# A change to a kernel

A Trainium2 kernel in raw Bass. Each change is traced through the code before it is run; then its result is given, and at the end why.

## The inputs

From the reference program:

~~~python
kernel_name = 'mk_vit_tower_cls_d2_tok_img768_r4_31c7b2'
~~~

The reference program's inputs, by name, type and shape:

~~~text
x: float32 [32, 3, 128, 128]
cls_tok: float32 [1, 1, 192]
L0_tok_a1_n1g: float32 [147]
L0_tok_a1_n1b: float32 [147]
L0_tok_a1_kqvw: float32 [147, 192]
L0_tok_a1_kqvb: float32 [192]
L0_tok_a1_projw: float32 [64, 64]
L0_tok_a1_projb: float32 [64]
L0_tok_a1_n2g: float32 [64]
L0_tok_a1_n2b: float32 [64]
L0_tok_a1_w1: float32 [64, 64]
L0_tok_a1_b1: float32 [64]
L0_tok_a1_w2: float32 [64, 64]
L0_tok_a1_b2: float32 [64]
L0_tok_a1_w: float32 [32, 64]
L0_tok_a2_n1g: float32 [576]
L0_tok_a2_n1b: float32 [576]
L0_tok_a2_kqvw: float32 [576, 192]
L0_tok_a2_kqvb: float32 [192]
L0_tok_a2_projw: float32 [64, 64]
L0_tok_a2_projb: float32 [64]
L0_tok_a2_n2g: float32 [64]
L0_tok_a2_n2b: float32 [64]
L0_tok_a2_w1: float32 [64, 64]
L0_tok_a2_b1: float32 [64]
L0_tok_a2_w2: float32 [64, 64]
L0_tok_a2_b2: float32 [64]
L0_tok_a2_w: float32 [32, 64]
L0_tok_proj_w: float32 [576, 192]
L0_tok_proj_b: float32 [192]
L0_attn_QW_w: float32 [192, 192]
L0_attn_QW_b: float32 [192]
L0_attn_KW_w: float32 [192, 192]
L0_attn_KW_b: float32 [192]
L0_attn_VW_w: float32 [192, 192]
L0_attn_VW_b: float32 [192]
L0_attn_OW_w: float32 [192, 192]
L0_attn_OW_b: float32 [192]
L0_ffn_ln1_g: float32 [192]
L0_ffn_ln1_b: float32 [192]
L0_ffn_qkv_w: float32 [576, 192]
L0_ffn_proj_w: float32 [192, 192]
L0_ffn_proj_b: float32 [192]
L0_ffn_ln2_g: float32 [192]
L0_ffn_ln2_b: float32 [192]
L0_ffn_gate_w: float32 [8, 192]
L0_ffn_gate_b: float32 [8]
L0_ffn_w1: float32 [8, 768, 192]
L0_ffn_b1: float32 [8, 768]
L0_ffn_w2: float32 [8, 192, 768]
L0_ffn_b2: float32 [8, 192]
L1_attn_A_w1: float32 [192, 384]
L1_attn_A_b1: float32 [384]
L1_attn_A_w2: float32 [384, 16]
L1_attn_A_b2: float32 [16]
L1_attn_B_w1: float32 [192, 384]
L1_attn_B_b1: float32 [384]
L1_attn_B_w2: float32 [384, 16]
L1_attn_B_b2: float32 [16]
L1_attn_C_w1: float32 [192, 384]
L1_attn_C_b1: float32 [384]
L1_attn_C_w2: float32 [384, 16]
L1_attn_C_b2: float32 [16]
L1_attn_d_w1: float32 [192, 192]
L1_attn_d_b1: float32 [192]
L1_attn_d_w2: float32 [192, 192]
L1_attn_d_b2: float32 [192]
L1_attn_D_param: float32 [192]
L1_attn_log_dt: float32 [192]
L1_ffn_Wg: float32 [8, 192]
L1_ffn_bg: float32 [8]
L1_ffn_W1: float32 [8, 469, 192]
L1_ffn_W2: float32 [8, 469, 192]
L1_ffn_W3: float32 [8, 192, 469]
~~~

## The kernel

This version passes the check below. Parts that the changes do not touch are left out, as marked.

~~~python
from contextlib import ExitStack
import concourse.bass as bass
from concourse import mybir
from concourse.alu_op_type import AluOpType as ALU
ACT = mybir.ActivationFunctionType
F32 = mybir.dt.float32
I32, U32 = mybir.dt.int32, mybir.dt.uint32
AX_X = mybir.AxisListType.X
PARTS = 128
BANK = 512
IMAGES, CHANNELS, SIDE = 32, 3, 128
EMB, FEATS = 64, 32
# ... lines 13 to 15 left out
def spread(ap, axis, n):
    shape = list(ap.shape)
    return ap.unsqueeze(axis).broadcast_to(shape[:axis] + [n] + shape[axis:])
def wait(eng, sem, n):
    if not isinstance(n, int) or n > 0:
        eng.wait_ge(sem, n)
class Stage:
    def __init__(self, nc, ctx, name):
        self.nc, self.ctx, self.name = nc, ctx, name
    def sbuf(self, name, shape, dtype=F32):
        return self.ctx.enter_context(self.nc.sbuf_tensor(f"{self.name}_{name}", shape, dtype))
    def psum(self):
        return self.ctx.enter_context(self.nc.psum_tensor(f"{self.name}_psum", [PARTS, 8 * BANK], F32))
    def sem(self, name):
        return self.nc.alloc_semaphore(name=f"{self.name}_{name}")
# ... lines 31 to 35 left out
class Later:
    KT = [(0, 128), (128, 128), (256, 128), (384, 128), (512, 65)]
    TAPS, DIM_IN = 9, 576
    def __init__(self, nc, ctx, src, w, pw, pb):
        self.nc, self.src, self.w, self.pw, self.pb = nc, src, w, pw, pb
        st = Stage(nc, ctx, "a2w")
        self.ident = st.sbuf("ident", [PARTS, PARTS])
# ... lines 43 to 50 left out
        self.X = [st.sbuf(f"X{p}", [PARTS, 4, self.DIM_IN]) for p in range(2)]
# ... lines 52 to 56 left out
        self.g2, self.n2b, self.b1r = (st.sbuf(n, [PARTS, 1]) for n in ("g2", "n2b", "b1r"))
# ... lines 58 to 72 left out
    def load(self, sp, step):
        w = self.w
        if step == 0:
            sp.wait_ge(self.s_clear, 7)
            for odd in range(2):
                p0, count = EMB * odd, self.TAPS // 2 + 1 - odd
# ... lines 79 to 84 left out
        elif step == 1:
            for half in range(2):
                p0 = EMB * half
# ... lines 88 to 93 left out
        else:
# ... lines 95 to 97 left out
            for odd in range(2):
                p0, count = EMB * odd, self.TAPS // 2 + 1 - odd
# ... lines 100 to 147 left out
def patches(nc, name, image, rows_c, dst, w, later):
    quads, tiles, steps = 2, 8, IMAGES
    KERN, MAIN, REM, SLOT = 147, 126, 21, 32
# ... lines 151 to 156 left out
    with ExitStack() as ctx:
        st = Stage(nc, ctx, name)
        ps = st.psum()
        ident = later.ident
        W = st.sbuf("W", [PARTS, COLS])
# ... lines 162 to 165 left out
        b1 = st.sbuf("b1", [PARTS, 1])
        b2 = st.sbuf("b2", [PARTS, EMB])
        mhalf = st.sbuf("mhalf", [PARTS, 8])
        epst = st.sbuf("eps", [PARTS, 8])
# ... lines 170 to 176 stand in the diff
            return each * (i - p + 2) // 2 if isinstance(i, int) else (i - p) * (each // 2) + each
        SPANS = ((2, 33), (0, 35), (0, 35), (0, 34))
        def copy(eng, i, p):
            eng.dma_start(dram(rows_c, i * IMG + 2 * LINE, [(SIDE, CHANNELS), (LINE, SIDE), (1, SIDE)]),
                          dram(image, i * (CHANNELS * SIDE * SIDE), [(SIDE * SIDE, CHANNELS), (SIDE, SIDE), (1, SIDE)])).then_inc(s["copied%d" % p], 16)
        def load(eng, i, p):
            wait(eng, s["norm"], i - 1)
            eng.sem_inc(s["load"], 1)
            eng.wait_ge(s["copied%d" % p], twice(16, i, p))
            eng.sem_inc(s["load"], 1)
            for ob, (x0, n) in enumerate(SPANS):
                eng.dma_start(X[p][32 * ob:32 * ob + 32, :, x0:x0 + n],
                              dram(rows_c, i * IMG + 32 * ob - 2 + x0, [(4 * LINE, 32), (SIDE, 21), (1, n)])).then_inc(s["x_in%d" % p], 16)
        with ExitStack() as ctx2:
            s2 = Stage(nc, ctx2, name + "_prep")
            s_w, s_v, s_id, s_ready, s_small, s_clear, s_mask, s_raw, s_gain, s_mean, s_wide, s_kq, s_kqs, s_feat, s_wb, s_b1, s_row, s_gb, s_pad = (
                s2.sem(n) for n in ("w", "v", "id", "ready", "small", "clear", "mask", "raw", "gain", "mean", "wide", "kq", "kqs", "feat", "wb", "b1", "row", "gb", "pad"))
            gb = s2.sbuf("gb", [2, KERN])
# ... lines 195 to 210 left out
            g2 = s2.sbuf("g2", [PARTS, 1])
# ... lines 212 to 216 left out
            def _(sp):
# ... lines 218 to 221 left out
                for ky in range(7):
                    for r in range(4 if ky == 6 else 1):
                        to = Wrem[SLOT * r + 1:SLOT * r + 1 + REM] if ky == 6 else W[REM * ky:REM * ky + REM]
# ... lines 225 to 229 left out
                for half_ in range(2):
                    p0 = EMB * half_
# ... lines 232 to 318 left out
            def _(pe):
# ... lines 320 to 333 left out
                nc.tensor.matmul(main, Call[0:SLOT, 0:MAIN], Wrem[0:SLOT, 0:3 * EMB], start=False, stop=True).then_inc(s_mean, 1)
                nc.tensor.matmul(rem, Crem[0:MAIN, :], W[0:MAIN, 0:3 * EMB], start=False, stop=False)
                nc.tensor.matmul(rem, Crem[0:SLOT, :], Wrem[0:SLOT, 0:3 * EMB], start=False, stop=True).then_inc(s_mean, 1)
# ... lines 337 to 341 left out
                for n, rows in enumerate((MAIN, PARTS)):
                    pe.wait_ge(s_kqs, n + 1)
                    nc.tensor.matmul(ps[0:rows, (5 + n) * BANK:(5 + n) * BANK + 2 * FEATS], WT[:, n, 0:rows], WB[:], start=True, stop=True).then_inc(s_feat, 1)
# ... lines 345 to 352 left out
        R = st.sbuf("R", [PARTS, tiles, SLOT])
# ... lines 354 to 358 left out
        sq = st.sbuf("sq", [PARTS, tiles, 2, EMB])
        xd = st.sbuf("xd", [PARTS, tiles, 2])
        v1 = [st.sbuf(f"v1{p}", [PARTS, tiles, EMB + 1]) for p in range(2)]
# ... lines 362 to 367 stand in the diff
        rden = st.sbuf("rden", [PARTS, 2, 4])
        y = st.sbuf("y", [PARTS, tiles, EMB])
        yb = st.sbuf("yb", [PARTS, tiles, EMB])
# ... lines 371 to 375 left out
        G = st.sbuf("G", [PARTS, tiles // 2, PARTS])
        O = [st.sbuf(f"O{p}", [PARTS, tiles, EMB]) for p in range(2)]
        BDz = later.BDz
# ... lines 379 to 386 stand in the diff
        def windows(p, r0, n):
            return bass.AP(X[p][:].tensor, 35 * r0, [list(X[p][:].ap[0]), [4, tiles], [35, n], [1, 7]])
        def live(i):
            return 0 <= i < steps if isinstance(i, int) else True
# ... lines 391 to 399 left out
        def upto(n):
            return min(n, steps) if isinstance(n, int) else n
        block = ctx.enter_context(nc.Block())
        @block.sync
        def _(sp):
# ... lines 405 to 410 left out
            def store(i, p):
                sp.wait_ge(s["fin"], i + 1)
                sp.sem_inc(s["load"], 1)
# ... lines 414 to 437 left out
        def _(pool):
# ... lines 439 to 449 left out
            nc.gpsimd.affine_select(out=mask[:], in_=mask[:], compare_op=ALU.is_ge, fill=0.0, base=SLOT - 1,
                                    pattern=[[SLOT, 4]], channel_multiplier=-1).then_inc(s["ones"], 1)
# ... lines 452 to 456 left out
            def body(t, p):
                l = t - 3
                if live(t):
# ... lines 460 to 463 left out
                    nc.gpsimd.tensor_tensor(R[:, :, 1:1 + REM].rearrange("p t (a b) -> p t a b", b=7), windows(p, 18, 3),
                                            spread(spread(rstd[:], 2, 3), 3, 7), ALU.mult).then_inc(s["tail"], 1)
                    wait(pool, s["tm0"], t)
                    wait(pool, s["tm1"], t)
                    nc.gpsimd.tensor_tensor(H[:].rearrange("p t (a b) -> p t a b", b=7), windows(p, 0, 18),
                                            spread(spread(rstd[:], 2, 18), 3, 7), ALU.mult).then_inc(s["norm"], 1)
                if live(l):
# ... lines 471 to 474 left out
                    nc.gpsimd.tensor_tensor(yb[:], y[:], spread(b2[:], 1, tiles), ALU.add).then_inc(s["yb"], 1)
                if isinstance(t, int) and t == 4:
                    later.clear(pool)
            schedule(pool, body, 3)
# ... lines 479 to 484 stand in the diff
                for j in range(tiles):
                    nc.vector.bn_stats(stats[:, j, :], window(p, j)).then_inc(s["stat"], 1)
            def aggregate(i):
                dve.wait_ge(s["stat"], tiles * (i + 1))
                wait(dve, s["eps1"], i)
                dve.sem_inc(s["gate"], 1)
                for j in range(tiles):
                    nc.vector.bn_aggr(mv[:, j, :], stats[:, j, :]).then_inc(s["aggr"], 1)
            def exponent(i, q):
                tl = slice(4 * q, 4 * q + 4)
                dve.wait_ge(s["sq%d" % q], i + 1)
                nc.vector.reduce_sum(xd[:, tl, :], sq[:, tl, :, :], axis=AX_X).then_inc(s["xd%d" % q], 1)
                dve.wait_ge(s["xd%d" % q], i + 1)
                wait(dve, s["exp"], i)
                dve.wait_ge(s["v%d" % q], i + 1)
                nc.vector.tensor_tensor(z[:, :, tl, :].rearrange("p a t f -> p t a f"), KQ[q][:, :, 3 * EMB:COLS].rearrange("p t (a f) -> p t a f", a=2),
                                        spread(xd[:, tl, :], 3, FEATS), ALU.subtract).then_inc(s["z%d" % q], 1)
            def keep_kp(i):
                dve.wait_ge(s["kp"], i + 1)
                wait(dve, s["num"], 2 * i)
                nc.vector.tensor_tensor(BD[:], spread(KP, 1, 4), spread(mask[:], 2, EMB + 1), ALU.mult).then_inc(s["kps"], 1)
            def attend(i, p):
                dve.wait_ge(s["num"], 2 * (i + 1))
                for b in range(2):
                    nc.vector.tensor_scalar(den[:, b, :], NUM[b][:, :, EMB], 1e-8 * FEATS, None, ALU.add).then_inc(s["den"], 1)
                dve.wait_ge(s["den"], 2 * (i + 1))
                nc.vector.reciprocal(rden[:], den[:]).then_inc(s["rden"], 1)
# ... lines 512 to 515 left out
                    nc.vector.tensor_tensor(y[:, 4 * b:4 * b + 4, :], NUM[b][:, :, 0:EMB], spread(rden[:, b, :], 2, EMB), ALU.mult).then_inc(s["ymul"], 1)
# ... lines 517 to 524 left out
                dve.sem_inc(s["gate"], 1)
# ... lines 526 to 559 left out
        def _(act):
# ... lines 561 to 566 left out
            def values(i, q, p):
# ... lines 568 to 570 left out
                if isinstance(i, int) and i == 0:
                    act.wait_ge(s["ones"], 3)
                nc.scalar.copy(v1[p][:, tl, 0:EMB], KQ[q][:, :, 2 * EMB:3 * EMB]).then_inc(s["v%d" % q], 1)
            def body(t, p):
                m, k, l, n = t - 1, t - 2, t - 3, t - 4
                if live(n):
                    act.wait_ge(s["m1"], n + 1)
                    wait(act, s["m2"], n)
                    nc.scalar.activation(G[:].rearrange("p t c -> p (t c)"), bank(0, half), ACT.Gelu, bias=b1[:, 0:1]).then_inc(s["gelu"], 1)
                if live(m):
                    values(m, 0, 1 - p)
# ... lines 582 to 595 stand in the diff
                    nc.scalar.copy(yT[:].rearrange("p t c -> p (t c)"), bank(7, half)).then_inc(s["yts"], 1)
                if live(t):
                    for q in range(quads):
                        act.wait_ge(s["tm%d" % q], t + 1)
                        wait(act, s["kq%d" % q], t)
                        nc.scalar.copy(hT[0:MAIN, q, :], ps[0:MAIN, q * BANK:(q + 1) * BANK]).then_inc(s["th%d" % q], 1)
                    act.wait_ge(s["tr"], t + 1)
                    nc.scalar.copy(RQ[:, 0:256], bank(3)[:, 0:256]).then_inc(s["rem"], 1)
                if live(m):
                    act.wait_ge(s["z0"], m + 1)
                    act.wait_ge(s["z1"], m + 1)
                    wait(act, s["kv"], m)
                    wait(act, s["qt"], m)
                    nc.scalar.activation(kpq[:].rearrange("p a t f -> p (a t f)"), z[:].rearrange("p a t f -> p (a t f)"), ACT.Exp).then_inc(s["exp"], 1)
            schedule(act, body, 4)
        @block.tensor
        def _(pe):
            def turn_tail(i):
                pe.wait_ge(s["tail"], i + 1)
                if isinstance(i, int) and i == 0:
                    pe.wait_ge(s["ones"], 4)
                wait(pe, s["z0"], i)
# ... lines 618 to 630 left out
            def add_tails(i, tiles_):
                for q, r in tiles_:
                    last = nc.tensor.matmul(KQ[q][:, r, :], RQ[SLOT * r:SLOT * r + SLOT, PARTS * q:PARTS * q + PARTS],
                                            Wrem[SLOT * r:SLOT * r + SLOT, :], start=True, stop=False)
# ... lines 635 to 639 left out
            def first_half(i):
                pe.wait_ge(s["rem"], i + 1)
                wait(pe, s["z0"], i)
                wait(pe, s["z1"], i)
# ... lines 644 to 650 left out
                add_mains(i, ((0, 1), (0, 3))).then_inc(s["kq0"], 1)
            def last_mains(i):
                add_mains(i, ((1, 2), (1, 0))).then_inc(s["kq1"], 1)
            def keys_values(i, p):
# ... lines 655 to 662 stand in the diff
                for q in range(quads):
                    last = nc.tensor.transpose(bank(7)[:, 256 + PARTS * q:256 + PARTS * q + PARTS],
                                               kpq[:, 1, 4 * q:4 * q + 4, :].rearrange("p t f -> p (t f)"), ident[:])
                last.then_inc(s["qt"], 1)
            def project_keys(i):
                pe.wait_ge(s["kvs"], i + 1)
                nc.tensor.matmul(KP, kvT[:].rearrange("p r f -> p (r f)"), projw1[:], start=True, stop=True).then_inc(s["kp"], 1)
            def numerators(i):
                pe.wait_ge(s["kps"], i + 1)
                pe.wait_ge(s["rq"], i + 1)
                wait(pe, s["yts"], i)
                for q in range(quads):
                    nc.tensor.matmul(NUM[q].rearrange("p t c -> p (t c)"), RQ[:, 256 + PARTS * q:256 + PARTS * q + PARTS], BD[:].rearrange("p r c -> p (r c)"),
                                     start=True, stop=True).then_inc(s["num"], 1)
            def turn_y(i):
                pe.wait_ge(s["norm2"], i + 1)
                pe.wait_ge(s["rq"], upto(i + 2))
# ... lines 680 to 683 left out
            def mlp1(i):
# ... lines 685 to 688 left out
                nc.tensor.matmul(bank(0, half), w1[:], yT[:].rearrange("p t c -> p (t c)"), start=True, stop=True).then_inc(s["m1"], 1)
# ... lines 690 to 697 left out
            def body(t, p):
# ... lines 699 to 716 left out
                    second_half(t - 1)
                if live(t):
                    turn_main(t, 0)
                if live(t - 2):
# ... lines 721 to 726 stand in the diff
                        pe.wait_ge(s["z1"], steps)
                    later.tensor(pe, ps, t - steps - 1)
            schedule(pe, body, 5)
DIM, SEQ, HALF = 192, 65, 96
TOKENS = IMAGES * SEQ
TILE, NTILE = 104, 20
def tokens(nc, later, dst, h0, cls):
    tiles, steps, width = 4, IMAGES // 2, 577
    dim, COLS = 576, 256
    KT = later.KT
# ... lines 737 to 740 left out
    with ExitStack() as ctx:
        st = Stage(nc, ctx, "a2")
        ps = st.psum()
        ident, W, PW, projw1, w1, w2, b1, b2 = later.ident, later.W, later.PW, later.projw1, later.w1, later.w2, later.b1, later.b2
        projb, mask, mhalf, epst, X = later.projb, later.mask, later.mhalf, later.epst, later.X
# ... lines 746 to 752 left out
        v1 = st.sbuf("v1", [PARTS, tiles, EMB + 1])
        z = st.sbuf("z", [PARTS, 2, tiles, FEATS])
        kpq = st.sbuf("kpq", [PARTS, 2, tiles, FEATS])
        kvT = st.sbuf("kvT", [EMB + 1, 4, FEATS])
        Q = st.sbuf("Q", [PARTS, PARTS])
        BD = st.sbuf("BD", [PARTS, 4, EMB + 1])
        den, rden = st.sbuf("den", [PARTS, tiles]), st.sbuf("rden", [PARTS, tiles])
        vp, y, yb = st.sbuf("vp", [PARTS, tiles, EMB]), st.sbuf("y", [PARTS, tiles, EMB]), st.sbuf("yb", [PARTS, tiles, EMB])
# ... lines 761 to 773 left out
        def bank(b, n=BANK):
            return ps[:, b * BANK:b * BANK + n]
        KQ = ps[:, 2 * BANK:4 * BANK].rearrange("p (t c) -> p t c", c=COLS)
        KV, KP = ps[0:EMB + 1, 6 * BANK:6 * BANK + 2 * FEATS], ps[:, 6 * BANK + 64:6 * BANK + 64 + EMB + 1]
        NUM = ps[:, 6 * BANK + 192:6 * BANK + 192 + 4 * (EMB + 1)].rearrange("p (t c) -> p t c", c=EMB + 1)
        PM = ps[:, BANK + PARTS:BANK + PARTS + DIM]
        def live(i):
            return 0 <= i < steps
# ... lines 782 to 852 left out
                nc.gpsimd.tensor_tensor(yb[:], y[:], spread(b2[:], 1, tiles), ALU.add).then_inc(s["yb"], 1)
# ... lines 854 to 874 left out
                dve.sem_inc(s["gate"], 1)
# ... lines 876 to 898 left out
                nc.vector.tensor_scalar(den[:], NUM[:, :, EMB], 1e-8 * FEATS, None, ALU.add).then_inc(s["den"], 1)
# ... lines 900 to 904 left out
                nc.vector.tensor_tensor(y[:], NUM[:, :, 0:EMB], spread(rden[:], 2, EMB), ALU.mult).then_inc(s["ymul"], 1)
# ... lines 906 to 917 left out
                dve.sem_inc(s["gate"], 1)
# ... lines 919 to 1030 left out
        def _(pe):
            def turn(i, k):
# ... lines 1033 to 1057 left out
                c0, rows = KT[k]
# ... lines 1059 to 1085 left out
                nc.tensor.transpose(bank(7)[:, 256:256 + PARTS], kpq[:, 1, :, :].rearrange("p t f -> p (t f)"), ident[:]).then_inc(s["qt"], 1)
# ... lines 1087 to 1092 left out
                nc.tensor.matmul(KP, kvT[:].rearrange("p r f -> p (r f)"), projw1[:], start=True, stop=True).then_inc(s["kp"], 1)
# ... lines 1094 to 1100 left out
                nc.tensor.matmul(NUM.rearrange("p t c -> p (t c)"), Q[:], BD[:].rearrange("p t c -> p (t c)"), start=True, stop=True).then_inc(s["num"], 1)
# ... lines 1102 to 1115 left out
                nc.tensor.matmul(bank(0, half), w1[:], yT[:].rearrange("p t c -> p (t c)"), start=True, stop=True).then_inc(s["m1"], 1)
# ... lines 1117 to 1194 left out
def attention(nc, name, src, raw, rows, known, stats, w, second):
    HG = 6
    with ExitStack() as ctx:
        st = Stage(nc, ctx, name)
        ident = st.sbuf("ident", [PARTS, PARTS])
# ... lines 1200 to 1207 left out
        with ExitStack() as ctx2:
            s2 = Stage(nc, ctx2, name + "_prep")
            ps = s2.psum()
            xT = s2.sbuf("xT", [HALF + 1, 2, TOKENS])
            xn = s2.sbuf("xn", [TILE, NTILE, DIM])
# ... lines 1213 to 1216 left out
            s_w, s_mask, s_own, s_t, s_ts, s_b, s_c, s_g, s_qk, s_e, s_v, s_vs = (
# ... lines 1218 to 1327 left out
        with ExitStack() as ctx2:
            s2 = Stage(nc, ctx2, name + "_images")
            ps = s2.psum()
            PAIRS, MAIN, SLOTS = IMAGES // 2, SEQ - 1, HEADS
# ... lines 1332 to 1503 left out
class NormedColumns:
    BANKS = 2
    PER = 4
    COPIES = 2 * (NTILE // PER)
    PIECES = [(0, 4), (4, 12), (12, 20)]
    def __init__(self, nc, st, ps, src, rows, xT, ident, xn, affine=None, raw=None, known=None, halves=True):
        self.nc, self.ps, self.src, self.rows, self.xT, self.ident, self.xn = nc, ps, src, rows, xT, ident, xn
        self.affine, self.raw, self.rounds = affine, raw, 2 if raw is not None else 1
        self.known, self.halves = known, halves
# ... lines 1513 to 1516 left out
        self.gb = st.sbuf("norm_gb", [HALF, 2, 2])
        self.loaded, self.gains, self.ident_done, self.consts, self.stat, self.moment, self.root, self.normed, self.in_psum, self.turned = (
            st.sem("norm_" + n) for n in ("loaded", "gains", "ident", "consts", "stat", "moment", "root", "normed", "in_psum", "turned"))
# ... lines 1520 to 1532 left out
        for to in (self.xT if self.halves else None, other):
# ... lines 1534 to 1541 left out
    def normalise(self, dve, meanwhile=None):
        nc, rows, tmp = self.nc, self.rows, self.tmp
        if self.src is not None:
            dve.wait_ge(self.loaded, 16)
        for r in range(self.rounds):
# ... lines 1547 to 1558 left out
            to = self.xn if r == self.rounds - 1 else rows
            for n, (a, b) in enumerate(self.PIECES):
                dve.wait_ge(self.root, len(self.PIECES) * r + n + 1)
                for i in range(a, b):
                    nc.vector.tensor_scalar(to[:, i, :], frm[:, i, :], tmp[:, 0, i:i + 1], self.rstd[:, i:i + 1], ALU.subtract, ALU.mult).then_inc(self.normed, 1)
    def turn(self, pe, then=None):
        for n in range(self.COPIES):
            g, kb = n // 2, n % 2
            wait(pe, self.turned, n - self.BANKS + 1)
            for j in range(self.PER):
                tile = self.PER * g + j
                pe.wait_ge(self.normed, NTILE * (self.rounds - 1) + tile + 1)
                c = (1 + n % self.BANKS) * BANK + TILE * j
                if self.halves:
                    last = self.nc.tensor.transpose(self.ps[0:HALF, c:c + TILE], self.xn[:, tile, HALF * kb:HALF * kb + HALF], self.ident[0:TILE, 0:TILE])
# ... lines 1574 to 1581 stand in the diff
        if then:
            then(self.COPIES // 2 - 1)
    def copy(self, act):
        if self.affine:
            act.wait_ge(self.gains, 64)
# ... lines 1587 to 1599 stand in the diff
    NL1 = 11
    SPAN = SEQ + 1
    COLS = IMAGES * SPAN
    HCOLS = COLS // 2
# ... lines 1604 to 1611 left out
    with ExitStack() as ctx:
        st = Stage(nc, ctx, name)
        ident = st.sbuf("ident", [PARTS, PARTS])
# ... lines 1615 to 1620 left out
        s_rep = st.sem("rep")
        with ExitStack() as ctx2:
            s2 = Stage(nc, ctx2, name + "_mlp")
            xT = s2.sbuf("xT", [HALF + 1, 2, TOKENS])
# ... lines 1625 to 1638 left out
            xn = s2.sbuf("xn", [TILE, NTILE, DIM])
            ps = s2.psum()
            norm = NormedColumns(nc, s2, ps, None, rows, xT, ident, xn, known=known)
            s_w, s_l1, s_act, s_l2, s_e2, s_sc, s_dt, s_c, s_edge, s_one, s_dtr, s_sel, s_exp, s_cl, s_ln, s_gain, s_skip = (
# ... lines 1643 to 1724 left out
            def l1(ft):
                return (PARTS * ft, PARTS) if ft < 9 else (9 * PARTS + HALF * (ft - 9), HALF)
            @block.tensor
            def _(pe):
# ... lines 1729 to 1746 left out
                for g in range(groups):
                    for ft in range(NL1):
                        c0, rows_ = l1(ft)
# ... lines 1750 to 1760 left out
            def _(act):
# ... lines 1762 to 1767 left out
                def evacuate2(g):
# ... lines 1769 to 1771 left out
                    for i, (_, slot, _) in enumerate(slots):
                        p = slice(32 * slot, 32 * slot + STATE)
                        got = ps[p, 4 * BANK:4 * BANK + GROUP].rearrange("p (i c) -> p i c", c=SEQ)
# ... lines 1775 to 1801 left out
        with ExitStack() as ctx2:
# ... lines 1803 to 1805 left out
            X = [s2.sbuf(f"X{p}", [PARTS, HCOLS]) for p in range(2)]
# ... lines 1807 to 1810 left out
            s_e, s_coef, s_x, s_scan, s_prod, s_acc, s_ev, s_lay, s_ld = (
# ... lines 1812 to 1893 left out
        with ExitStack() as ctx2:
            s2 = Stage(nc, ctx2, name + "_last")
            ps = s2.psum()
            s_t, s_res = s2.sem("t"), s2.sem("res")
# ... lines 1898 to 1917 left out
def experts(nc, name, rows, base, h_out, known, stats, xs, ys, w, gated):
# ... lines 1919 to 1927 left out
    XW = 2 * DIM if gated else DIM
    with ExitStack() as ctx:
        st = Stage(nc, ctx, name)
# ... lines 1931 to 1934 left out
        ident = st.sbuf("ident", [PARTS, PARTS])
# ... lines 1936 to 1939 left out
        with ExitStack() as ctx2:
            s2 = Stage(nc, ctx2, name + "_route")
            xT = s2.sbuf("xT", [TILE, 2, TOKENS])
            xn = s2.sbuf("xn", [TILE, NTILE, DIM])
# ... lines 1944 to 1975 left out
            flatT = xT[:].rearrange("p a c -> p (a c)")
# ... lines 1977 to 1981 left out
            s_g, s_keep, s_zero, s_gt, s_gts, s_lg, s_cst, s_v, s_oh, s_rank, s_slot, s_exp, s_inv, s_up = (
                s2.sem(n) for n in ("g", "keep", "zero", "gt", "gts", "lg", "cst", "v", "oh", "rank", "slot", "exp", "inv", "up"))
            parts1 = 2 if gated else 1
# ... lines 1985 to 1991 stand in the diff
            for part in range(parts1):
                for kb in range(2):
                    for f0 in range(0, nft, 4):
                        jobs.append((1, part, kb, fts[f0:f0 + 4]))
            for f0, (c0, k) in enumerate(fts):
                jobs.append((2, f0, 0, [(c0, k)]))
# ... lines 1998 to 2013 left out
            def _(sp):
# ... lines 2015 to 2038 left out
                if not gated:
                    sp.wait_ge(s_b, 32)
# ... lines 2041 to 2058 left out
                norm.roots(pool)
            @block.tensor
            def _(pe):
                def body(e, p):
# ... lines 2063 to 2079 stand in the diff
                                last = nc.tensor.transpose(ps[0:k, b + HALF * h:b + HALF * h + HALF], raw2[p][:, h, c0:c0 + k], ident[0:HALF, 0:HALF])
                        last.then_inc(s_t, 1)
                pe.wait_ge(norm.ident_done, 2)
                pe.wait_ge(s_g, 32)
# ... lines 2084 to 2086 left out
                last.then_inc(s_gt, 1)
                first_experts(body)
                pe.wait_ge(s_gts, 1)
                def logits(g):
                    pe.wait_ge(norm.turned, 2 * (g + 1))
                    for i in range(norm.PER * g, norm.PER * (g + 1)):
                        for kb in range(2):
                            last = nc.tensor.matmul(ps[0:TILE, 2 * EXPERTS + EXPERTS * i:2 * EXPERTS + EXPERTS * i + EXPERTS],
                                                    xT[0:HALF + kb, kb, TILE * i:TILE * i + TILE], GT[0:HALF + kb, kb, :], start=(kb == 0), stop=(kb == 1))
                    last.then_inc(s_lg, 1)
                norm.turn(pe, logits)
                def rank():
                    pe.wait_ge(s_oh, 1)
                    pe.wait_ge(s_up, 2)
                    pe.wait_ge(norm.turned, norm.COPIES)
# ... lines 2102 to 2112 left out
            def _(dve):
# ... lines 2114 to 2180 left out
                got = ps[:, 2 * BANK:2 * BANK + ntiles]
                if gated:
                    nc.vector.tensor_copy(source[:], got)
                    link(nc.vector.tensor_scalar(away[:], got, 0.0, float(ROWS), ALU.is_equal, ALU.mult))
                    link(nc.vector.tensor_tensor(away[:], away[:], got, ALU.add))
                    nc.vector.tensor_scalar(target[:], away[:], -1.0, None, ALU.add)
                else:
                    link(nc.vector.tensor_copy(target[:], got))
# ... lines 2189 to 2195 left out
            def _(act):
                def body(e, p):
                    for n, (kind, a, kb, ts) in enumerate(jobs):
                        act.wait_ge(s_t, njobs * e + n + 1)
                        b = (3 + n % nbanks) * BANK
                        if kind == 1:
                            c0 = a * hidden + ts[0][0]
# ... lines 2203 to 2209 stand in the diff
                            else:
                                to = W1[0:HALF, kb, bass.ds(e, 1), c0:c0 + k].rearrange("p a c -> p (a c)")
                                nc.scalar.copy(to, ps[0:HALF, b:b + k]).then_inc(s_e, 1)
                        else:
                            k = ts[0][1]
                            to = W2[0:k, a, bass.ds(e, 1), :].rearrange("p a c -> p (a c)")
                            nc.scalar.copy(to, ps[0:k, b:b + DIM]).then_inc(s_e, 1)
                norm.ones(act)
                first_experts(body)
                norm.copy(act)
# ... lines 2220 to 2225 left out
        with ExitStack() as ctx2:
            s2 = Stage(nc, ctx2, name + "_tiles")
            ps = s2.psum()
            RING = 4
            X = [s2.sbuf(f"X{p}", [PARTS, XW]) for p in range(RING)]
            XT = [s2.sbuf(f"XT{p}", [PARTS if gated else HALF + 1, 2, PARTS]) for p in range(2)]
            GT = [s2.sbuf(f"GT{p}", [PARTS, nft, PARTS]) for p in range(2)]
            mine = [s2.sbuf(f"mine{p}", [HALF + 1, 2, hidden] if direct else [PARTS, cut]) for p in range(RING)]
            G = None if direct else s2.sbuf("G", [PARTS, hidden])
            act_out = s2.sbuf("act_out", [PARTS, hidden]) if gated else G
            Y = [s2.sbuf(f"Y{p}", [PARTS, DIM]) for p in range(2)]
            gb = s2.sbuf("gb", [HALF, 2, 2])
# ... lines 2238 to 2245 stand in the diff
                return ps[0:HALF, PARTS * kb:PARTS * kb + PARTS]
            def across(f, n):
                return ps[:, BANK + PARTS * f:BANK + PARTS * (f + n)]
            def hid(c):
# ... lines 2250 to 2255 left out
            def live(i):
                return 0 <= i < ntiles if isinstance(i, int) else True
# ... lines 2258 to 2265 left out
            def landed(t, n):
                return 16 * (t // RING + 1) if isinstance(t, int) else (t - n) * (16 // RING) + 16
# ... lines 2268 to 2294 left out
            def _(pool):
                def gather(t):
                    if t < ntiles:
                        wait(pool, s_y if gated else s_xt, t - RING + 1)
                        nc.gpsimd.indirect_dma_start(out=X[t % RING][:], out_offset=None, in_=dram(xs, 0, [(XW, TOKENS + 1), (1, XW)]),
                                                     in_offset=bass.IndirectOffsetOnAxis(ap=source[:, t:t + 1], axis=0)).then_inc(s_in[t % RING], 16)
                def scatter(t):
                    pool.wait_ge(s_y, t + 1)
                    wait(pool, s_out[(t - 1) % 2], 16 * ((t + 1) // 2))
                    if gated:
                        nc.gpsimd.indirect_dma_start(out=h_out, out_offset=bass.IndirectOffsetOnAxis(ap=target[:, t:t + 1], axis=0),
                                                     in_=Y[t % 2][:], in_offset=None, bounds_check=TOKENS - 1, oob_is_err=False).then_inc(s_out[t % 2], 16)
                    else:
                        nc.gpsimd.indirect_dma_start(out=dram(ys, 0, [(DIM, ROWS + TOKENS + 1), (1, DIM)]),
                                                     out_offset=bass.IndirectOffsetOnAxis(ap=target[:, t:t + 1], axis=0),
# ... lines 2310 to 2317 left out
            @block.tensor
            def _(pe):
                def turn(t, n):
# ... lines 2321 to 2329 stand in the diff
                    last.then_inc(s_xt, 1)
                def second(k, p):
                    e = expert(pe, k)
                    if direct:
                        pe.wait_ge(s_g1, 2 * k + 2)
                    else:
                        pe.wait_ge(s_gts, 2 * k + 2)
                    wait(pe, s_y, k - 1)
                    for f, (c0, w_) in enumerate(fts):
                        last = nc.tensor.matmul(made(p), GT[p][0:w_, f, :], W2[0:w_, f, bass.ds(e, 1), :].rearrange("p a c -> p (a c)"),
                                                start=(f == 0), stop=(f == nft - 1))
                    last.then_inc(s_l2, 1)
                def body_direct(t, n):
# ... lines 2343 to 2346 left out
                    if live(m):
                        q = (n - 1) % RING
                        pe.wait_ge(s_mine[q], 2 * landed(m, q))
                        pe.wait_ge(s_xts, m + 1)
                        wait(pe, s_g1, 2 * (m - 1))
                        for f in range(nft):
# ... lines 2353 to 2355 left out
                            if f in (3, nft - 1):
                                last.then_inc(s_l1, 1)
                    if live(k):
                        second(k, p)
                def body_turned(t, n):
# ... lines 2361 to 2364 left out
                    if live(m):
                        pe.wait_ge(s_g, gper * t)
                        wait(pe, s_gts, 2 * m)
                        for f, (c0, k) in enumerate(fts):
                            last = nc.tensor.transpose(ps[0:k, BANK + PARTS * f:BANK + PARTS * f + PARTS], G[:, c0:c0 + k], ident[:])
                        last.then_inc(s_gt, 1)
                    if live(t):
                        e = expert(pe, t)
                        pe.wait_ge(s_xts, t + 1)
                        wait(pe, s_g1, t if gated else 2 * t)
                        if gated:
                            wait(pe, s_g2, t)
# ... lines 2377 to 2382 stand in the diff
                    if live(m):
                        second(m, 1 - p)
                schedule(pe, body_direct if direct else body_turned)
            @block.scalar
            def _(act):
                if not gated:
                    act.wait_ge(s_gb, 64)
                def body_direct(t, n):
                    p = n % 2
                    m = t - 1
                    if live(m):
                        wait(act, s_l2, m - 1)
                        for c, (f, w_) in enumerate(((0, 4), (4, nft - 4))):
                            act.wait_ge(s_l1, 2 * m + c + 1)
                            nc.scalar.activation(GT[1 - p][:, f:f + w_, :].rearrange("p f c -> p (f c)"), hidT(1 - p, f, w_), ACT.Gelu).then_inc(s_g1, 1)
# ... lines 2398 to 2403 stand in the diff
                        nc.scalar.copy(GT[1 - p][:, 4:, :].rearrange("p f c -> p (f c)"), across(4, nft - 4)).then_inc(s_gts, 1)
                    if live(t):
                        for c in range(1 if gated else 2):
                            act.wait_ge(s_l1, 2 * t + c + 1)
                            if c == 0:
                                wait(act, s_g2 if gated else s_gt, t)
                            nc.scalar.activation(act_out[:, cut * c:cut * c + cut], hid(c), ACT.Silu if gated else ACT.Gelu).then_inc(s_g1, 1)
                schedule(act, body_direct if direct else body_turned)
            @block.vector
            def _(dve):
                if not gated:
                    for p in range(2):
                        nc.vector.memset(XT[p][HALF:HALF + 1, :, :], 1.0)
                    dve.wait_ge(s_gb, 64)
                def columns(t, p):
# ... lines 2419 to 2425 stand in the diff
                    last.then_inc(s_xts, 1)
                def finish(k, n):
                    p = n % 2
                    if not gated:
                        e = expert(dve, k)
                    dve.wait_ge(s_l2, k + 1)
                    if not isinstance(k, int) or k >= 2:
                        dve.wait_ge(s_out[p], 16 * (k // 2) if isinstance(k, int) else (k - p) * 8)
                    if gated:
                        nc.vector.tensor_tensor(Y[p][:], made(p), X[n][:, DIM:2 * DIM], ALU.add).then_inc(s_y, 1)
                    else:
                        nc.vector.tensor_tensor(Y[p][:], made(p), B2[:, bass.ds(e, 1), :].rearrange("p a c -> p (a c)"), ALU.add).then_inc(s_y, 1)
                def body(t, n):
# ... lines 2439 to 2442 left out
                    if live(m) and not direct:
                        dve.wait_ge(s_gt, t)
                        wait(dve, s_l2, m - 1)
                        if gated:
                            nc.vector.tensor_copy(GT[1 - p][:, 0:3, :].rearrange("p f c -> p (f c)"), across(0, 3)).then_inc(s_gts, 1)
                            w_ = fts[3][1]
                            nc.vector.tensor_copy(GT[1 - p][0:w_, 3, :], ps[0:w_, BANK + 3 * PARTS:BANK + 4 * PARTS]).then_inc(s_gts, 1)
                        else:
                            nc.vector.tensor_copy(GT[1 - p][:, 0:4, :].rearrange("p f c -> p (f c)"), across(0, 4)).then_inc(s_gts, 1)
# ... lines 2452 to 2490 left out
        return nc.dram_tensor(name, shape, F32, kind="Internal").ap()
# ... lines 2492 to 2537 left out
~~~

## The check

Each version is built for the chip and then run in the instruction-level simulator with its race detector on. The run must end, and the outputs must be finite and agree with the reference within bounds. A version can fail by a data race, a semaphore race, a deadlock, NaN or inf, wrong values, a read of memory that it has not written, or a refusal by the build. The simulator fills memory that was never written with NaN and refuses most reads of bytes that still belong to an earlier tile.

## Change 1, to the kernel above

~~~diff
--- before.py
+++ after.py
@@ -170,7 +170,7 @@
         X = [st.sbuf(f"X{p}", [PARTS, 21, 35]) for p in range(2)]
         names = ("x_in0", "x_in1", "out0", "out1", "copied0", "copied1", "border", "edge", "zero", "ones", "load", "gate",
                  "stat", "aggr", "eps1", "rstd1", "tail", "norm", "tr", "tm0", "tm1", "rem", "th0", "th1", "tails", "kq0", "kq1",
-                 "sq0", "sq1", "v0", "v1", "xd0", "xd1", "z0", "z1", "exp", "kv", "kvs", "qt", "rq", "kp", "kps", "num", "den", "rden", "ymul", "y", "yb",
+                 "sq0", "sq1", "v0", "v1", "xd0", "xd1", "z0", "z1", "exp", "kv", "kvp", "ke", "kvs", "same", "qt", "rq", "kp", "kps", "num", "den", "rden", "ymul", "y", "yb",
                  "stat2", "aggr2", "eps2", "rstd2", "norm2", "yt", "yts", "m1", "gelu", "m2", "fin")
         s = {n: st.sem(n) for n in names}
         def twice(each, i, p):
@@ -362,6 +362,9 @@
         z = st.sbuf("z", [PARTS, 2, tiles, FEATS])
         kpq = st.sbuf("kpq", [PARTS, 2, tiles, FEATS])
         kvT = st.sbuf("kvT", [EMB + 1, 4, FEATS])
+        kvP = st.sbuf("kvP", [PARTS, EMB + 1])
+        one = st.sbuf("one", [PARTS, FEATS])
+        same = st.sbuf("same", [PARTS, 4, FEATS])
         BD = st.sbuf("BD", [PARTS, 4, EMB + 1])
         mask = st.sbuf("mask", [PARTS, 4])
         den = st.sbuf("den", [PARTS, 2, 4])
@@ -379,8 +382,8 @@
         def bank(b, n=BANK):
             return ps[:, b * BANK:b * BANK + n]
         KQ = [ps[:, (2 + 2 * q) * BANK:(4 + 2 * q) * BANK].rearrange("p (t c) -> p t c", c=COLS) for q in range(quads)]
-        KV, KP = ps[0:EMB + 1, 6 * BANK:6 * BANK + FEATS], ps[:, 6 * BANK + 64:6 * BANK + 64 + EMB + 1]
-        NUM = [ps[:, 6 * BANK + 192:6 * BANK + 192 + 4 * (EMB + 1)].rearrange("p (t c) -> p t c", c=EMB + 1),
+        KV, KE, KP = ps[:, 6 * BANK:6 * BANK + EMB + 1], ps[0:EMB + 1, 6 * BANK:6 * BANK + PARTS], ps[:, 6 * BANK + 128:6 * BANK + 128 + EMB + 1]
+        NUM = [ps[:, 6 * BANK + 200:6 * BANK + 200 + 4 * (EMB + 1)].rearrange("p (t c) -> p t c", c=EMB + 1),
                ps[:, 7 * BANK:7 * BANK + 4 * (EMB + 1)].rearrange("p (t c) -> p t c", c=EMB + 1)]
         def window(p, j):
             return X[p][:, :, 4 * j:4 * j + 7]
@@ -479,6 +482,9 @@
         @block.vector
         def _(dve):
             dve.wait_ge(s["ones"], 7)
+            nc.vector.reduce_sum(one[:], ident[:].rearrange("p (r f) -> p f r", f=FEATS), axis=AX_X).then_inc(s["same"], 1)
+            dve.wait_ge(s["same"], 1)
+            nc.vector.tensor_copy(same[:], spread(one[:], 1, 4)).then_inc(s["same"], 1)
             def statistics(i, p):
                 wait(dve, s["aggr"], tiles * i)
                 dve.wait_ge(s["x_in%d" % p], twice(16 * IN_DMAS, i, p))
@@ -582,14 +588,18 @@
                     squares(m, 0)
                 if live(k):
                     act.wait_ge(s["kv"], k + 1)
-                    wait(act, s["kp"], k)
-                    nc.scalar.copy(kvT[:], spread(KV, 1, 4)).then_inc(s["kvs"], 1)
+                    wait(act, s["ke"], k)
+                    nc.scalar.copy(kvP[:], KV).then_inc(s["kvp"], 1)
                     act.wait_ge(s["qt"], k + 1)
                     wait(act, s["num"], 2 * k)
                     nc.scalar.copy(RQ[:, 256:256 + PARTS * quads], bank(7)[:, 256:256 + PARTS * quads]).then_inc(s["rq"], 1)
                 if live(m):
                     squares(m, 1)
                     values(m, 1, 1 - p)
+                if live(k):
+                    act.wait_ge(s["ke"], k + 1)
+                    wait(act, s["kp"], k)
+                    nc.scalar.copy(kvT[:].rearrange("p r f -> p (r f)"), KE).then_inc(s["kvs"], 1)
                 if live(l):
                     act.wait_ge(s["yt"], l + 1)
                     wait(act, s["m1"], l)
@@ -655,8 +665,14 @@
                 pe.wait_ge(s["exp"], i + 1)
                 wait(pe, s["ymul"], 2 * i - 1)
                 for j in range(tiles):
-                    last = nc.tensor.matmul(KV, v1[p][:, j, :], kpq[:, 0, j, :], start=(j == 0), stop=(j == tiles - 1))
+                    r = j % 4
+                    last = nc.tensor.matmul(KV[SLOT * r:SLOT * r + SLOT, :], kpq[:, 0, j, :], v1[p][:, j, :], start=(j < 4), stop=(j >= 4))
                 last.then_inc(s["kv"], 1)
+            def sum_keys(i):
+                pe.wait_ge(s["kvp"], i + 1)
+                if isinstance(i, int) and i == 0:
+                    pe.wait_ge(s["same"], 2)
+                nc.tensor.matmul(KE, kvP[:], same[:].rearrange("p r f -> p (r f)"), start=True, stop=True).then_inc(s["ke"], 1)
             def turn_queries(i):
                 pe.wait_ge(s["exp"], i + 1)
                 wait(pe, s["ymul"], 2 * i)
@@ -721,6 +737,8 @@
                     turn_queries(t - 2)
                 if live(t - 1):
                     last_mains(t - 1)
+                if live(t - 2):
+                    sum_keys(t - 2)
                 if isinstance(t, int) and steps + 1 <= t < steps + 4:
                     if t == steps + 1:
                         pe.wait_ge(s["z0"], steps)
@@ -1574,8 +1592,7 @@
                 elif kb == 0:
                     last = self.nc.tensor.transpose(self.ps[:, c:c + TILE], self.xn[:, tile, 0:PARTS], self.ident[0:TILE, 0:TILE])
                 else:
-                    self.nc.tensor.transpose(self.ps[0:EMB, c:c + TILE], self.xn[:, tile, PARTS:DIM], self.ident[0:TILE, 0:TILE])
-                    last = self.nc.tensor.matmul(self.ps[EMB:PARTS, c:c + TILE], self.xn[:, tile, PARTS:DIM], self.ident[0:TILE, 0:TILE], start=True, stop=True)
+                    last = self.nc.tensor.transpose(self.ps[0:EMB, c:c + TILE], self.xn[:, tile, PARTS:DIM], self.ident[0:TILE, 0:TILE])
             last.then_inc(self.in_psum, 1)
             if then and kb == 1 and g >= 1:
                 then(g - 1)
@@ -1587,13 +1604,16 @@
         for n in range(self.COPIES):
             g, kb = n // 2, n % 2
             act.wait_ge(self.in_psum, n + 1)
-            rows = HALF if self.halves else PARTS
+            rows = HALF if self.halves else EMB if kb else PARTS
             out = self.xT[0:rows, kb, self.PER * TILE * g:self.PER * TILE * (g + 1)]
             got = self.ps[0:rows, (1 + n % self.BANKS) * BANK:(1 + n % self.BANKS) * BANK + self.PER * TILE]
             if self.affine:
                 self.nc.scalar.activation(out, got, ACT.Identity, scale=self.gb[:, 0, kb:kb + 1], bias=self.gb[:, 1, kb:kb + 1]).then_inc(self.turned, 1)
             else:
-                self.nc.scalar.copy(out, got).then_inc(self.turned, 1)
+                last = self.nc.scalar.copy(out, got)
+                if kb and not self.halves:
+                    last = self.nc.scalar.copy(self.xT[EMB:PARTS, kb, self.PER * TILE * g:self.PER * TILE * (g + 1)], got)
+                last.then_inc(self.turned, 1)
 def state_space(nc, name, rows, known, stats, gains, bandc, w):
     GROUP = 4 * SEQ
     groups = TOKENS // GROUP
@@ -1985,7 +2005,7 @@
             raw1 = [s2.sbuf(f"raw1{p}", [PARTS, parts1, nft, DIM]) for p in range(2)]
             raw2 = [s2.sbuf(f"raw2{p}", [HALF, 2, hidden]) for p in range(2)]
             s_in = [s2.sem(f"in{p}") for p in range(2)]
-            s_b, s_t, s_e, s_gate, s_free = s2.sem("b"), s2.sem("t"), s2.sem("e"), s2.sem("gate"), s2.sem("free")
+            s_b, s_t, s_e, s_gate = s2.sem("b"), s2.sem("t"), s2.sem("e"), s2.sem("gate")
             whole = hidden // PARTS
             left = hidden - whole * PARTS
             jobs = []
@@ -2063,17 +2083,11 @@
                     pe.wait_ge(s_in[p], 16 * ndma * (e - p + 2) // 2 if isinstance(e, int) else (e - p) * (8 * ndma) + 16 * ndma)
                     for n, (kind, a, kb, ts) in enumerate(jobs):
                         wait(pe, s_e, njobs * e + n - (nbanks - 1))
-                        if gated and kind == 1 and kb:
-                            pe.sem_inc(s_free, 1)
                         b = (3 + n % nbanks) * BANK
                         if kind == 1:
-                            p0, m0, m1 = (EMB * a * kb, PARTS * kb, DIM if kb else PARTS) if gated else (0, HALF * kb, HALF * kb + HALF)
+                            m0, m1 = (PARTS * kb, DIM if kb else PARTS) if gated else (HALF * kb, HALF * kb + HALF)
                             for f, (c0, k) in enumerate(ts):
-                                to, part = ps[p0:p0 + m1 - m0, b + PARTS * f:b + PARTS * f + k], raw1[p][0:k, a, c0 // PARTS, m0:m1]
-                                if p0:
-                                    last = nc.tensor.matmul(to, part, ident[0:k, 0:k], start=True, stop=True)
-                                else:
-                                    last = nc.tensor.transpose(to, part, ident[0:k, 0:k])
+                                last = nc.tensor.transpose(ps[0:m1 - m0, b + PARTS * f:b + PARTS * f + k], raw1[p][0:k, a, c0 // PARTS, m0:m1], ident[0:k, 0:k])
                         else:
                             c0, k = ts[0]
                             for h in range(2):
@@ -2203,7 +2217,7 @@
                             k = sum(x[1] for x in ts)
                             if gated and kb:
                                 to = W1r[EMB * a:EMB * a + EMB, bass.ds(e, 1), 0:k].rearrange("p a c -> p (a c)")
-                                nc.scalar.copy(to, ps[EMB * a:EMB * a + EMB, b:b + k]).then_inc(s_e, 1)
+                                nc.scalar.copy(to, ps[0:EMB, b:b + k]).then_inc(s_e, 1)
                             elif gated:
                                 to = W1[:, bass.ds(e, 1), c0:c0 + k].rearrange("p a c -> p (a c)")
                                 nc.scalar.copy(to, ps[:, b:b + k]).then_inc(s_e, 1)
@@ -2238,8 +2252,8 @@
             s_in = [s2.sem(f"in{p}") for p in range(RING)]
             s_mine = [s2.sem(f"mine{p}") for p in range(RING)]
             s_out = [s2.sem(f"out{p}") for p in range(2)]
-            s_gb, s_xt, s_xts, s_l1, s_g1, s_g2, s_gt, s_gts, s_l2, s_y = (
-                s2.sem(n) for n in ("gb", "xt", "xts", "l1", "g1", "g2", "gt", "gts", "l2", "y"))
+            s_gb, s_xt, s_xts, s_xu, s_l1, s_g1, s_g2, s_gt, s_gts, s_l2, s_y = (
+                s2.sem(n) for n in ("gb", "xt", "xts", "xu", "l1", "g1", "g2", "gt", "gts", "l2", "y"))
             s_g = s_g2 if gated else s_g1
             gper = 1 if gated else 2
             def turned(kb):
@@ -2321,9 +2335,9 @@
                     pe.wait_ge(s_in[n], landed(t, n))
                     wait(pe, s_xts, t)
                     if gated:
+                        wait(pe, s_xu, t)
                         nc.tensor.transpose(ps[:, 0:PARTS], X[n][:, 0:PARTS], ident[:])
-                        nc.tensor.transpose(ps[0:EMB, PARTS:2 * PARTS], X[n][:, PARTS:DIM], ident[:])
-                        last = nc.tensor.matmul(ps[EMB:PARTS, PARTS:2 * PARTS], X[n][:, PARTS:DIM], ident[:], start=True, stop=True)
+                        last = nc.tensor.transpose(ps[0:EMB, PARTS:2 * PARTS], X[n][:, PARTS:DIM], ident[:])
                     else:
                         for kb in range(2):
                             last = nc.tensor.transpose(turned(kb), X[n][:, HALF * kb:HALF * kb + HALF], ident[:])
@@ -2377,6 +2391,7 @@
                         for c in range(2):
                             nc.tensor.matmul(hid(c), XT[p][:, 0, :], W1[:, bass.ds(e, 1), cut * c:cut * c + cut].rearrange("p a c -> p (a c)"), start=True, stop=False)
                         pe.wait_ge(s_mine[n], landed(t, n))
+                        pe.wait_ge(s_xu, t + 1)
                         for c in range(2):
                             p0 = EMB * c
                             nc.tensor.matmul(hid(c), XT[p][p0:p0 + EMB, 1, :], mine[n][p0:p0 + EMB, :], start=False, stop=True).then_inc(s_l1, 1)
@@ -2398,6 +2413,10 @@
                 def body_turned(t, n):
                     p = n % 2
                     m = t - 1
+                    if live(t) and gated:
+                        act.wait_ge(s_xt, t + 1)
+                        wait(act, s_l1, 2 * (t - 1))
+                        nc.scalar.copy(XT[p][EMB:PARTS, 1, :], ps[0:EMB, PARTS:2 * PARTS]).then_inc(s_xu, 1)
                     if live(m) and nft > 4:
                         act.wait_ge(s_gt, t)
                         wait(act, s_l2, m - 1)
@@ -2419,7 +2438,8 @@
                     dve.wait_ge(s_xt, t + 1)
                     wait(dve, s_l1, 2 * (t - 1))
                     if gated:
-                        last = nc.vector.tensor_copy(XT[p][:].rearrange("p k c -> p (k c)"), ps[:, 0:2 * PARTS])
+                        nc.vector.tensor_copy(XT[p][:, 0, :], ps[:, 0:PARTS])
+                        last = nc.vector.tensor_copy(XT[p][0:EMB, 1, :], ps[0:EMB, PARTS:2 * PARTS])
                     else:
                         for kb in range(2):
                             last = nc.vector.tensor_scalar(XT[p][0:HALF, kb, :], turned(kb), gb[:, 0, kb:kb + 1], gb[:, 1, kb:kb + 1], ALU.mult, ALU.add)
~~~

### Trace

1. Hunks in order.
 - Semaphores `kvp`, `ke`, `same` are added to `patches`.
 - SBUF `kvP` [128,65], `one` [128,32] and `same` [128,4,32] are added.
 - Bank 6 is laid out anew: KV is columns 0-64 on 128 partitions, KE columns 0-127 on partitions 0-64, KP columns 128-192, NUM[0] columns 200-459.
 - VectorE builds `one` and `same`.
 - ScalarE copies KV to `kvP`, and later KE to `kvT`.
 - PE writes KV by column tile, and `sum_keys` is new, called after `last_mains`.
 - In `NormedColumns` with halves off, the second transpose of each pair writes 64 rows, and ScalarE copies them twice.
 - `s_free` goes, and the gated expert weights with `kb`=1 are turned into `ps[0:64]` only.
 - In the gated tiles, `s_xu` is new: PE makes one 64-row transpose, ScalarE fills `XT[p][64:128, 1, :]`, and VectorE fills the rest.

2. Arithmetic of the new sum. `one[p,f]` sums `ident[p,32r+f]`, so it is 1 where p mod 32 = f. KV row 32r+f holds tiles r and r+4. KE[c,(r,f)] = sum over p of `kvP[p,c]`·`same[p,r,f]`, which sums the four quadrants and repeats the result four times. That is the old `kvT`. Operands are K=128, M=65, N=128, and the output is `ps[0:65, ...]`. The shapes agree.

3. Do the eight KV matmuls lose partial sums? j=0..3 carry `start=True` on quadrants 0..3, and j=4..7 add on the same quadrants. The Trainium skill on PSUM says that `start` clears bits per bank and written quadrant, so the four groups are independent. KP and NUM[0] keep their data, since only bits are cleared. NUM[0] ends at 200+260=460, below 512. All row groups are used by each matmul, so no two row tiles meet in the bank.

4. Is bank 6 reused too early? KE overlaps KV. `sum_keys(i)` waits `kvp` i+1, posted by the ScalarE read of KV. The next `keys_values(i+1)` waits `ymul` 2i+1. That needs `num` 2(i+1), hence `kps`, `kp` and `kvs` at i+1, and `kvs` is posted by the read of KE. For i=0, KV is first written with no predecessor. For i=1, `ymul` 1 means NUM[0] of image 0 has been read. For i=31 the chain is the same. Closed by `wait(pe, s["ymul"], 2 * i - 1)`.

5. Are the SBUF buffers guarded? `kvP` is rewritten only after `wait(act, s["ke"], k)`, and `kvT` after `wait(act, s["kp"], k)`. `same` is written once, and PE waits for 2 at i=0. VectorE waits `same` 1 between its two new instructions, as the VectorE rule on same-engine reads after writes requires.

6. Can the new order deadlock? On ScalarE in trip t: `kv`(t-2), `qt`(t-2), the q=1 squares and values of t-1, then `ke`(t-2). On PE: `turn_queries(t-2)`, `last_mains(t-1)`, `sum_keys(t-2)`. At t=2, `kq1` for image 1 precedes `ke` for image 0, so ScalarE reaches the `ke` wait with what it needs. At t=33, `sum_keys(31)` stands before `later.tensor`. The calls of `project_keys` and `mlp1` are left out. `keys_values(t-2)` itself needs image t-3's numerators, which fits `project_keys(t-3)` in that trip. No printed cycle is found.

7. `NormedColumns`: PE writes `ps[0:64]`, and both ScalarE copies read it after `in_psum`. The second one, which posts `turned`, completes after the first on a strict FIFO engine. Input at partition 0 and output at 64 are separate operands, each within 128 partitions. The affine branch would leave the upper half unwritten, but its `gb` has only 96 rows and so is for halves. No printed caller turns halves off.

8. Expert weights: for `kb`=1, `m0, m1` = 128, 192, so 64 rows go to `ps[0:64]`. ScalarE copies them to `W1r[64a:64a+64]`, a = 0 and 1. The bank is reused behind `s_e`. The removed `sem_inc(s_free)` carried no wait of its own, and no printed line waits on `s_free`. Closed.

9. Gated tiles, reuse. PE at t=0 transposes tile 0 into `ps[:, 0:128]` and `ps[0:64, 128:256]`. At t=1 it waits `s_xts` 1 and `s_xu` 1, so both readers are done before the overwrite. Both XT writers wait `s_l1` 2(t-1): at t=2 that is 2, tile 0's matmuls, the last readers of `XT[0]`. The consumer waits `s_xts` t+1 and, for the second half, `s_xu` t+1. No byte is read before it is written.

10. Gated tiles, the two readers. A bank is 512 columns, so columns 0-255 all lie in bank 0. VectorE has `dve.wait_ge(s_xt, t + 1)` and `wait(dve, s_l1, 2 * (t - 1))`, then reads `ps[:, 0:PARTS]` and `ps[0:EMB, PARTS:2 * PARTS]`. ScalarE has `act.wait_ge(s_xt, t + 1)` and `wait(act, s_l1, 2 * (t - 1))`, then reads `ps[0:EMB, PARTS:2 * PARTS]`. Does anything order them? VectorE never waits on `s_xu` and ScalarE never waits on `s_xts` in the printed lines. `s_xt` is one increment that releases both.

11. Test at t=0. Neither side has an `s_l1` wait, and both start on `s_xt` 1. At t=5 both need `s_xt` 6 and `s_l1` 8, again the same events. At the last tile the pattern is unchanged. PE's waits order only the next transposes after both reads, not one read against the other. The reads meet in bank 0, quadrants 0 and 1.

12. Is read against read harmless? The Trainium skill's PSUM page counts ScalarE-read with VectorE-read on one bank and quadrant as a `PSUM_COLLISION`, measured even on disjoint columns, with readers getting wrong data. Before the change only VectorE read this bank here, in one copy. Elsewhere the engines are kept apart: `exponent` waits `v0`/`v1`, posted by ScalarE's read of the same KQ banks. That wait also covers PE's reuse of KQ, so it does not prove that the detector counts two reads.

13. SBUF growth is about 0.9 KiB per partition in `patches`. No total can be formed, nor can the number of live semaphores.

14. Weighing. The attention rewrite holds on its printed lines. The one fault found is the unordered pair of bank-0 reads in `columns` and the new ScalarE copy, present on every gated tile. The forecast is a PSUM bank conflict between ScalarE and VectorE. The remaining doubt is whether the detector treats two reads as a conflict, since the bytes themselves are consistent.

Verdict before the run: it fails with a data race (chance of passing: 35 in 100).

### Result

The version failed with a data race.

~~~text
PsumBankConflict: PSUM bank conflict (core 0): Activation READ(glu_tiles_psum) and the earlier DVE READ(glu_tiles_psum) both use PSUM bank 0, partitions 0-31, and nothing orders them: the earlier instruction is DVE instruction #3083 and engine Activation is only synchronized with DVE instructions through #3081.
Prior Instruction I-17929 : DVE TensorCopy out=[dt.float32@glu_tiles_XT0_set+128:[[256, 64], [1, 128]]] in=[dt.float32@glu_tiles_psum_set+128:[[4096, 64], [1, 128]]]  update:S[glu_tiles_xts]++1
Current Instruction I-17846 : ACT TensorCopy wait:S[glu_tiles_xt]>=1 out=[dt.float32@glu_tiles_XT0_set+16512:[[256, 64], [1, 128]]] in=[dt.float32@glu_tiles_psum_set+128:[[4096, 64], [1, 128]]]  update:S[glu_tiles_xu]++1
~~~

## Trying a fix

Steps 10 to 12 of the trace found this. The message's Prior is the second `XT0` copy in `columns`, which posts `glu_tiles_xts`. Its Current is the new ScalarE copy, with only `s_xt` 1 behind it. ScalarE must wait for `s_xts` t+1.

~~~diff
--- before.py
+++ after.py
@@ -2416,4 +2416,5 @@
                     if live(t) and gated:
                         act.wait_ge(s_xt, t + 1)
+                        act.wait_ge(s_xts, t + 1)
                         wait(act, s_l1, 2 * (t - 1))
                         nc.scalar.copy(XT[p][EMB:PARTS, 1, :], ps[0:EMB, PARTS:2 * PARTS]).then_inc(s_xu, 1)
~~~

ScalarE now reads bank 0 after both VectorE copies, and PE's next transpose already waits for `s_xts` and `s_xu`, so tiles stay apart. Deadlock is the new risk, but `columns(t)` needs only `s_xt` t+1 and `s_l1` 2(t-1), and PE already needs `s_xts` t+1 before `second(t-1)`. VectorE's left-out order therefore likely fits. Bank 6's readers are chained. A fault hidden behind this message remains the main doubt. Chance of passing: 87 in 100.

The patched version passed the check.

The pass confirms that the bank-0 reads were the fault and that the added wait closes no cycle, as the forecast of this try expected with a guess at VectorE's left-out order; the patched version was not run on a chip. It cures the fault. The overlap that it removes is the fault itself, since both VectorE copies read bank 0 in quadrants 0 and 1, where ScalarE's copy reads too. A wait for `s_xu` t+1 in `columns` before its reads would order the same reads the other way round; that form was not run, and whether it closes a cycle depends on VectorE's left-out lines. The rest of change 1 stays, no hunk proven alone.

## Why change 1 failed

The rule comes from the message and from the Trainium skill's PSUM page: two engines on one bank and quadrant must be ordered, reads included. In the passing kernel VectorE alone read this transposed pair, in one copy, so no second reader needed ordering.

A chip would probably be harmed too. The skill measured ScalarE-read with VectorE-read as a collision with status 1004 and mostly wrong data; one increment frees both reads, so overlap is likely.

The trace in hindsight. Steps 10 and 11 decided it, and they hold. Step 12's open doubt, whether two reads count, is settled: the checker reports READ against READ. Recounted, the numbers hold: NUM[0] ends at 460, `s_l1` is 8 at t=5, new SBUF is 900 bytes per partition. Step 6's deadlock check rests partly on left-out calls of `project_keys` and `mlp1`; the patched version keeps that rewrite and completes. It also runs without the `s_free` increment of step 8, though no run tests that removal alone.

To carry over. When a PSUM evacuation is split between ScalarE and VectorE, check that their reads are ordered by a semaphore or lie in different banks (or different quadrants), even though neither writes PSUM.
